# A change to a kernel

A Trainium2 kernel in raw Bass. Each change is traced through the code before it is run; then its result is given, and at the end why.

## The inputs

From the reference program:

~~~python
kernel_name = 'mk_gnn_resnorm_d1_gnn_r32_950bf6'
~~~

The reference program's inputs, by name, type and shape:

~~~text
x: float32 [50000, 128]
src: int32 [50000]
dst: int32 [50000]
edge_attr_3: float32 [50000, 3]
edge_weight: float32 [50000]
L0_gnn_W_up0: float32 [32, 32]
L0_gnn_W_up1: float32 [32, 32]
L0_gnn_mlp_w0: float32 [8, 64]
L0_gnn_mlp_b0: float32 [64]
L0_gnn_mlp_w1: float32 [64, 64]
L0_gnn_mlp_b1: float32 [64]
L0_gnn_mlp_w2: float32 [64, 128]
L0_gnn_mlp_b2: float32 [128]
L0_gnn_W_out0: float32 [64, 32]
L0_gnn_W_out1: float32 [64, 32]
~~~

## The kernel

This version passes the check below. Parts that the changes do not touch are left out, as marked.

~~~python
from contextlib import ExitStack
import concourse.bass as bass
from concourse import mybir
from concourse.alu_op_type import AluOpType as ALU
F32 = mybir.dt.float32
I32 = mybir.dt.int32
ACT = mybir.ActivationFunctionType
AX_X = mybir.AxisListType.X
P = 128
N = 50000
E = 50000
D = 128
MUL = 32
NB = 8
HID = 64
AVG = 16.0
EPS = 1e-5
G = 4
ROWE = G * P
UNITS = -(-E // ROWE)
FULL = E // ROWE
TILES = UNITS * G
PAIRS = UNITS // 2
LAG = 6
RING = 4
SRING = 8
STATS_AFTER = 4
NORM_AFTER = STATS_AFTER + 1
RATE = 3 / 4
FAR = 100.0
DENSE_FROM = 4
SPARE = (G + 1) * P
MIDW = 9 * MUL
ROWS = 13
CHUNK = P * ROWS
CHUNKS = N // CHUNK
REST = N - CHUNKS * CHUNK
PIECE = 625
PIECES = N // PIECE
PIECES_FIRST = 2
ROUNDS = 3
SSTEPS = 5 + 3 * ROUNDS
RSQRT_BITS = float(0x5f3759df)
assert UNITS % 2 == 0 and LAG <= SRING and (UNITS - 2) % SRING == 0 and UNITS <= P and FULL == UNITS - 1 and FULL >= 96
assert NORM_AFTER > STATS_AFTER and NORM_AFTER > RING // 2 and (UNITS - 2) % RING == 0 and CHUNKS % 2 == 0 and PIECES % 2 == 0 and N % PIECE == 0 and REST <= P
def bass_gnn(nc, x, src, dst, edge_vec, edge_len, W_up0, W_up1, w0, b0, w1, b1, w2, b2, W_out0, W_out1, out):
    acc = nc.dram_tensor("acc", (N + SPARE, D), F32, kind="Internal").ap()
    ctx = ExitStack()
    with ctx:
        def sb(name, shape, dt=F32):
            return ctx.enter_context(nc.sbuf_tensor(name, shape, dt))
        def psum(name, shape):
            return ctx.enter_context(nc.psum_tensor(name, shape, F32))
        def sem(name):
            return ctx.enter_context(nc.semaphore(name))
        ident = sb("ident", [P, P])
        backward = sb("backward", [P, P])
        earlier = sb("earlier", [P, P])
        dump_row = sb("dump_row", [P, G], I32)
        dump_rowf = sb("dump_rowf", [P, G])
        zeros = sb("zeros", [P, SPARE // P, D])
        minus_k = sb("minus_k", [P, NB])
        up_raw = sb("up_raw", [P, D])
        up = sb("up", [P, D])
        mlp0_raw = sb("mlp0_raw", [G * NB, 2, 2 * HID])
        mlp0 = sb("mlp0", [G * NB, 2, 2 * HID])
        mlp1 = sb("mlp1", [2 * HID, 2 * HID])
        mlp2 = sb("mlp2", [2 * HID, 2, D])
        start = sb("start", [HID, 2])
        bias0 = sb("bias0", [2 * HID, 1])
# ... lines 71 to 75 left out
        dst_raw = sb("dst_raw", [UNITS, G, P], I32)
        src_rawf = sb("src_rawf", [UNITS, G, P])
        dst_rawf = sb("dst_rawf", [UNITS, G, P])
        len_raw = sb("len_raw", [UNITS, G, P])
        vec_raw = sb("vec_raw", [UNITS, G, P, 3])
        low_raw = sb("low_raw", [UNITS, G])
        high_raw = sb("high_raw", [UNITS, G])
        low = sb("low", [1, UNITS, G])
        high = sb("high", [1, UNITS, G])
        meet = sb("meet", [1, UNITS, G * (G - 1) // 2])
        meet_too = sb("meet_too", [1, UNITS, G * (G - 1) // 2])
        piece_int = sb("piece_int", [1, UNITS], I32)
        pieces = sb("pieces", [1, UNITS])
        meet_unit = sb("meet_unit", [1, UNITS])
        by_index = sb("by_index", [1, PAIRS])
        scatter_orders = sb("scatter_orders", [1, UNITS], I32)
        least = [sb(f"least{k}", [1, 2 * P]) for k in range(2)]
        final_int = sb("final_int", [1, PAIRS], I32)
        rising = sb("rising", [1, PAIRS])
        final = sb("final", [1, 1 + PAIRS])
# ... lines 96 to 101 left out
        index = sb("index", [P, UNITS, 2, G], I32)
        vec_all = sb("vec_all", [P, TILES, 3])
        vec_sq = sb("vec_sq", [P, TILES, 3])
        norm = sb("norm", [P, TILES])
        len_all = sb("len_all", [P, TILES])
        beyond = sb("beyond", [P, TILES])
        len_clip = sb("len_clip", [P, TILES])
        basis_all = sb("basis_all", [P, TILES, NB])
        sender = sb("sender", [P, SRING, G, D])
        basis = sb("basis", [P, 2, G * NB])
        dst_now = sb("dst_now", [P, 2, G])
# ... lines 113 to 124 left out
        sumT = sb("sumT", [P, 2, G, 2, P])
        msg = sb("msg", [P, RING, G, D])
        total = sb("total", [P, 4, ROWS, D])
        normed = sb("normed", [P, 2, ROWS, D])
# ... lines 129 to 154 left out
        acc_init = [sem(f"acc_init{b}") for b in range(2)]
        spare_rows = sem("spare_rows")
        table_step = sem("table_step")
        scatter_tables = sem("scatter_tables")
        tables = sem("tables")
        dve_pre = sem("dve_pre")
        act_pre = sem("act_pre")
        dump_ready = sem("dump_ready")
        prepared = sem("prepared")
        directions_ready = sem("directions_ready")
        weights = sem("weights")
        zeroed = sem("zeroed")
        index_in = sem("index_in")
        pool_passed = sem("pool_passed")
        sp_passed = sem("sp_passed")
        gathered = [sem(f"gathered{b}") for b in range(2)]
        basis_staged = sem("basis_staged")
        basisT_ps = sem("basisT_ps")
        senderT_ps = sem("senderT_ps")
        dst_ps = sem("dst_ps")
        basisT_ready = sem("basisT_ready")
        senderT_ready = sem("senderT_ready")
        hid0_ps = sem("hid0_ps")
        hid0_ready = sem("hid0_ready")
        hid1_ps = sem("hid1_ps")
# ... lines 180 to 186 left out
        rowf_ready = sem("rowf_ready")
        dve_step = sem("dve_step")
        dve_step_dot = sem("dve_step_dot")
        wts_ready = sem("wts_ready")
        mid_ready = sem("mid_ready")
        sum_ps = [sem(f"sum_ps{r}") for r in range(2)]
        sum_ready = [sem(f"sum_ready{r}") for r in range(2)]
        msg_ps = sem("msg_ps")
        msg_ready = sem("msg_ready")
        scattered = [[sem(f"scattered{b}_{i}") for i in range(G)] for b in range(2)]
        total_in = [sem(f"total_in{b}") for b in range(2)]
        stat_step = sem("stat_step")
        shift_ready = sem("shift_ready")
        stats_ready = sem("stats_ready")
        normed_ready = sem("normed_ready")
        stored = [sem(f"stored{b}") for b in range(2)]
        block = ctx.enter_context(nc.Block())
        WEIGHT_DMAS = 1 + 3 + G + 2 + 2 + 4 + 1 + 4
        def load_edges(engine, arrays):
            for to, v, w in arrays:
                flat = v if w == 1 else v.rearrange("e c -> (e c)")
                rows = to[:, :, :].rearrange("r q p -> r (q p)") if w == 1 else to[:, :, :, :].rearrange("r q p c -> r (q p c)")
                engine.dma_start(rows[0:96, :], flat[0:96 * ROWE * w].rearrange("(r e) -> r e", r=96)
                                 ).then_inc(edges_in, 16)
            engine.wait_ge(cleared, 4)
            for to, v, w in arrays:
                flat = v if w == 1 else v.rearrange("e c -> (e c)")
                rows = to[:, :, :].rearrange("r q p -> r (q p)") if w == 1 else to[:, :, :, :].rearrange("r q p c -> r (q p c)")
                for r0, r1 in ((96, FULL), (FULL, UNITS)):
                    n = (min(E, r1 * ROWE) - r0 * ROWE) * w
                    engine.dma_start(rows[r0:r1, 0:n // (r1 - r0)],
                                     flat[r0 * ROWE * w:r0 * ROWE * w + n].rearrange("(r e) -> r e", r=r1 - r0)
                                     ).then_inc(edges_in, 16)
        def column(v):
            return v.rearrange("(k a) -> k a", a=1)
        def wide(a, axis, n):
            a = a.unsqueeze(axis)
            shape = list(a.shape)
            shape[axis] = n
            return a.broadcast_to(shape)
        def turns(a, w):
            return a.rearrange("p (j w) (q r) -> p w q j r", w=2, r=2)[:, w]
        def row_tiles(a, w):
            return a[:, w:w + 3:2, 0:UNITS].rearrange("p q (j r) -> p q j r", r=2)
        @block.sync
        def _(sp):
            load_edges(sp, [(dst_raw, dst, 1), (vec_raw, edge_vec, 3)])
            sp.wait_ge(zeroed, 1)
            sp.dma_start(acc[N:N + SPARE, :].rearrange("(p k) d -> p k d", p=P), zeros[:, :, :]).then_inc(spare_rows, 16)
            def copy(h, b, waits=True):
                if waits:
                    sp.wait_ge(acc_init[b], 16 * h)
                    sp.sem_inc(sp_passed, 1)
                rows = bass.ds(N - PIECE - (2 * h + b) * PIECE, PIECE)
                to, of = (a[rows, :].rearrange("n d -> (n d)").rearrange("(p f) -> p f", p=P) for a in (acc, x))
                sp.dma_start(to, of).then_inc(acc_init[b], 16)
            for k in range(PIECES_FIRST):
                copy(k // 2, k % 2, waits=k >= 2)
# ... lines 245 to 259 left out
            for h in range(2):
                for k in range(2):
                    w = W_out0 if h == 0 and k == 0 else W_out1
                    sp.dma_start(out_raw[2 * MUL * k:2 * MUL * (k + 1), h, MUL * k:MUL * (k + 1)], w
                                 ).then_inc(loaded, 16)
# ... lines 265 to 270 left out
            def load(h, b):
                c = 2 * h + b
                sp.wait_ge(stats_ready, c + 1)
                sp.wait_ge(normed_ready, c + 1)
                sp.dma_start(total[:, bass.ds(2 * (h % 2) + b, 1), :, :].rearrange("p b r d -> p (b r d)"),
                             acc[bass.ds(N - CHUNK - c * CHUNK, CHUNK), :].rearrange("(p r) d -> p (r d)", p=P)
                             ).then_inc(total_in[b], 16)
            def landed(j):
                for i in range(G):
                    sp.wait_ge(scattered[1][i], 16 * j + 16)
            def store(h, b):
                c = 2 * h + b
                sp.wait_ge(normed_ready, c + 5)
                sp.sem_inc(sp_passed, 1)
                sp.dma_start(out[bass.ds(N - CHUNK - c * CHUNK, CHUNK), :].rearrange("(p r) d -> p (r d)", p=P),
                             normed[:, b, :, :].rearrange("p r d -> p (r d)")).then_inc(stored[b], 16)
            def orders_of(at):
                order = sp.value_load(dense_orders[0:1, bass.ds(at, 1)], min_val=0, max_val=2 * CHUNKS - 2)
                return [(order // 4, b, (order // 2 if b else order) % 2) for b in range(2)]
            def pair(j, stores=True):
                if stores:
                    for h, b, now in orders_of(j + 1):
                        with sp.If(now):
                            store(h, b)
                for h, b, now in orders_of(j + NORM_AFTER):
                    with sp.If(now):
                        landed(j)
                        load(h, b)
            with sp.Fori(0, PAIRS - 1) as j:
                pair(j)
            pair(PAIRS - 1, stores=False)
            landed(PAIRS - 1)
            done = sp.value_load(done_count[0:1, 0:1], min_val=0, max_val=CHUNKS - 1)
            with sp.If(done % 2):
# ... lines 305 to 310 left out
            sp.wait_ge(normed_ready, CHUNKS + 1)
            sp.dma_start(total[0:REST, CHUNKS % 4, 0, :], acc[0:REST, :]).then_inc(total_in[0], 16)
            for b in range(2):
                sp.wait_ge(stored[b], 16 * (CHUNKS // 2 + 2 - b))
        @block.gpsimd
        def _(pool):
# ... lines 317 to 324 left out
            pool.memset(out_raw[:, :, :], 0.0).then_inc(consts, 1)
            for k in range(NB):
                pool.memset(minus_k[:, k:k + 1], float(-k))
            pool.memset(ident[:, :], 0.0)
            pool.memset(backward[:, :], 0.0)
            pool.iota(by_index[:, :], [[1, PAIRS]], base=0, channel_multiplier=0,
                      allow_small_or_imprecise_dtypes=True)
            pool.memset(final[:, :], 0.0)
            pool.memset(dense_orders[:, :], 0)
            for a in least:
                pool.memset(a[:, :], float(N))
            pool.memset(earlier[:, :], 1.0).then_inc(consts, 1)
            pool.wait_ge(consts, 2)
            pool.affine_select(out=ident[:, :], in_=ident[:, :], compare_op=ALU.not_equal, fill=1.0,
                               base=0, pattern=[[-1, P]], channel_multiplier=1).then_inc(consts, 1)
            pool.affine_select(out=backward[:, :], in_=backward[:, :], compare_op=ALU.not_equal, fill=1.0,
                               base=1 - UNITS, pattern=[[1, P]], channel_multiplier=1).then_inc(consts, 1)
            pool.affine_select(out=earlier[:, :], in_=earlier[:, :], compare_op=ALU.is_gt, fill=0.0,
                               base=0, pattern=[[-1, P]], channel_multiplier=1).then_inc(consts, 1)
            def gathers(u):
                if u >= 2:
                    pool.wait_ge(gathered[u % 2], 16 * G * (u // 2))
                if u >= SRING:
                    pool.wait_ge(senderT_ps, u - SRING + 1)
                for i in range(G):
                    pool.indirect_dma_start(sender[:, u % SRING, i, :], None, x,
                                            bass.IndirectOffsetOnAxis(ap=index[:, u, 0, i:i + 1], axis=0)
                                            ).then_inc(gathered[u % 2], 16)
            def scatters(v):
                c = v % 2
                order = pool.value_load(scatter_orders[0:1, v:v + 1], min_val=2, max_val=2 * PIECES - 1)
                pool.wait_ge(acc_init[0], 16 * (order // 4) + 16)
                pool.wait_ge(acc_init[1], 16 * ((order + 2) // 4))
                meets = order % 2
                pool.wait_ge(rows_ready, v + 1)
                pool.wait_ge(msg_ready, v + 1)
                if v >= 1:
                    for i in range(G):
                        pool.wait_ge(scattered[1 - c][i], 16 * ((v + 1) // 2))
                for i in range(G):
                    if i >= 1:
                        if v >= 2:
                            pool.wait_ge(scattered[c][i - 1], 16 * (v // 2) + 16 * meets)
                        else:
                            pool.wait_ge(scattered[c][i - 1], 16)
                    pool.sem_inc(pool_passed, 1)
                    pool.indirect_dma_start(acc, bass.IndirectOffsetOnAxis(ap=index[:, v, 1, i:i + 1], axis=0),
                                            msg[:, v % RING, i, :], None, compute_op=ALU.add
                                            ).then_inc(scattered[c][i], 16)
            pool.wait_ge(index_in, 1)
            for u in range(LAG):
                gathers(u)
            pool.wait_ge(spare_rows, 16)
            pool.wait_ge(scatter_tables, 1)
            for v in range(UNITS):
                if v + LAG < UNITS:
                    gathers(v + LAG)
                scatters(v)
        @block.tensor
        def _(pe):
            pe.wait_ge(consts, 5)
            pe.wait_ge(edges_f32, 1)
            pe.wait_ge(edges_in, 16 * 12)
            for a, to in ((src_rawf, ps_src), (dst_rawf, ps_dst), (len_raw, ps_len)):
                for q in range(G):
                    mm = pe.transpose(to[:, q, 0:UNITS], a[:, q, :], backward[0:UNITS, 0:UNITS])
                mm.then_inc(planes, 1)
            for c, to in enumerate(ps_vec):
                for q in range(G):
                    mm = pe.transpose(to[:, q, 0:UNITS], vec_raw[:, q, :, c], backward[0:UNITS, 0:UNITS])
                mm.then_inc(planes, 1)
            pe.wait_ge(tile_ends, 2)
            for a, to in ((low_raw, ps_low), (high_raw, ps_high)):
                for q in range(G):
                    mm = pe.transpose(to[0:1, q, 0:UNITS], a[:, q:q + 1], backward[0:UNITS, 0:UNITS])
                mm.then_inc(ends_ps, 1)
            pe.wait_ge(weights, 6)
# ... lines 402 to 405 left out
            def turn(u, k):
                b = k % 2
                pe.wait_ge(basis_staged, u + 1)
                if k >= 1:
                    pe.wait_ge(hid1_ready, u)
                pe.transpose(ps_hid[0:G * NB, 2, :], basis[:, b, :], ident[:, :]).then_inc(basisT_ps, 1)
                if k >= 1:
                    pe.wait_ge(same_ready, u)
                for i in range(G):
                    mm = pe.transpose(ps_dst[:, i, :], dst_now[:, b, i:i + 1].broadcast_to([P, P]), ident[:, :])
                mm.then_inc(dst_ps, 1)
                pe.wait_ge(gathered[b], u * (16 * G // 2) + 16 * G - 16 * G * b // 2)
                if k >= 1:
                    pe.wait_ge(senderT_ready, u)
                for i in range(G):
                    mm = pe.transpose(ps_sT[:, P * i:P * (i + 1)], sender[:, k % SRING, i, :], ident[:, :])
                mm.then_inc(senderT_ps, 1)
            def hidden0(u, k):
                b = k % 2
                pe.wait_ge(basisT_ready, u + 1)
                for q in range(2):
                    mm = pe.matmul(ps_hid[:, q, :], mlp0[:, q, :], basisT[:, b, :], start=True, stop=True)
                mm.then_inc(hid0_ps, 1)
            def hidden1(u, k):
                pe.wait_ge(hid0_ready, u + 1)
                pe.matmul(ps_hid[:, 2:4, :], mlp1[:, :], hid0[:, k % 2, :], start=True, stop=True
                          ).then_inc(hid1_ps, 1)
            def project_up(u, k):
                b = k % 2
                pe.wait_ge(senderT_ready, u + 1)
                if k >= 1:
                    pe.wait_ge(up_used, u)
                for i in range(G):
                    mm = pe.matmul(ps_up[:, i, :], senderT[:, b, P * i:P * (i + 1)], up[:, :], start=True, stop=True)
                mm.then_inc(up_ps, 1)
            def radial(u, k):
                b = k % 2
                pe.wait_ge(hid1_ready, u + 1)
                for i in range(G):
                    mm = pe.matmul(ps_wts[:, i, :], hid1[:, b, P * (i // 2):P * (i // 2 + 1)], mlp2[:, i % 2, :],
                                   start=True, stop=True)
                mm.then_inc(wts_ps, 1)
            def sums(v, k, r):
                b = k % 2
                if r == 0:
                    pe.wait_ge(mid_ready, v + 1)
                if k >= 1:
                    pe.wait_ge(sum_ready[r], v)
                for i in range(2):
                    for h in range(2):
                        mm = pe.matmul(ps_sum[r][:, i, h, :], mid[:, b, 2 * r + i, P * h:P * (h + 1)],
                                       same[:, b, 2 * r + i, :], start=True, stop=True)
                mm.then_inc(sum_ps[r], 1)
            def project_out(v, k):
                b = k % 2
                if k >= 1:
                    pe.wait_ge(msg_ready, v)
                for i in range(G):
                    if i % 2 == 0:
                        pe.wait_ge(sum_ready[i // 2], v + 1)
                    for h in range(2):
                        mm = pe.matmul(ps_msg[:, i, 2 * MUL * h:2 * MUL * (h + 1)], sumT[:, b, i, h, :],
                                       outw[:, h, :], start=True, stop=True)
                mm.then_inc(msg_ps, 1)
            def unit(u, k, following=True, tail=False):
# ... lines 471 to 479 left out
                if not tail:
                    radial(u, k)
                if following and not tail:
                    turn(u + 1, k + 1)
                if k >= 1:
                    project_out(u - 1, k - 1)
            turn(0, 0)
            for u in range(SRING):
                unit(u, u)
            with pe.Fori(1, (UNITS - 2) // SRING) as j:
                for k in range(SRING):
                    unit(SRING * j + k, SRING + k)
            unit(UNITS - 2, UNITS - 2)
            unit(UNITS - 1, UNITS - 1, following=False)
            unit(UNITS, UNITS, tail=True)
        @block.scalar
        def _(act):
            load_edges(act, [(src_raw, src, 1), (len_raw, edge_len, 1)])
            for b in range(2):
                act.dma_start(start[:, b:b + 1], column(b0)).then_inc(stored[b], 16)
            len_units = len_all[:, :].rearrange("p (v i) -> p v i", i=G)
            vec_units = vec_all[:, :, :].rearrange("p (v i) c -> p v i c", i=G)
            for k, (a, to) in enumerate([(ps_len, len_units)] + [(ps_vec[c], vec_units[:, :, :, c]) for c in range(3)]):
                act.wait_ge(planes, 3 + k)
                for w in range(2):
                    mm = act.copy(turns(to, w), row_tiles(a, w))
                mm.then_inc(act_planes, 1)
            act.wait_ge(dve_pre, 3)
            for k in range(NB):
                mm = act.activation(basis_all[:, :, k], len_clip[:, :], ACT.Square, scale=float(NB - 1),
# ... lines 510 to 519 left out
            for k in range(4):
                for h in range(2):
                    rows = slice(MUL * k, MUL * (k + 1))
                    y = 3 ** 0.5 if k == 2 or (k == 0 and h == 1) else 1.0
                    mm = act.mul(outw[rows, h, :], out_raw[rows, h, :], by * y)
                mm.then_inc(weights, 1)
            def stage(u, k):
                b = k % 2
                act.copy(basis[:, b, :].rearrange("p (i k) -> p i k", k=NB), basis_all[:, bass.ds(u * G, G), :])
                act.copy(dst_now[:, b, :], dst_all[:, bass.ds(u, 1), :].rearrange("p v i -> p (v i)")
                         ).then_inc(basis_staged, 1)
            def sums_out(v, k, r):
                b = k % 2
                act.wait_ge(sum_ps[r], v + 1)
                act.copy(sumT[:, b, 2 * r:2 * r + 2, :, :], ps_sum[r][:, :, :, :]).then_inc(sum_ready[r], 1)
            def msg_out(v, k):
                b = k % 2
                act.wait_ge(msg_ps, v + 1)
                slot = bass.ds(v % RING, 1)
                if k >= RING:
                    for i in range(G):
                        act.wait_ge(scattered[b][i], 8 * (v - b) - 8 * RING + 16)
                act.copy(msg[:, slot, :, 0:MUL].rearrange("p s i k -> p (s i) k"), ps_msg[:, :, 0:MUL])
                act.copy(msg[:, slot, :, MUL:D].rearrange("p s i (k c) -> p (s i) c k", c=3),
                         ps_msg[:, :, MUL:D].rearrange("p i (c k) -> p i c k", c=3)).then_inc(msg_ready, 1)
            def turned(u, k, stage_next=True):
                b = k % 2
                act.wait_ge(basisT_ps, u + 1)
                act.copy(basisT[:, b, :], ps_hid[0:G * NB, 2, :]).then_inc(basisT_ready, 1)
                act.wait_ge(senderT_ps, u + 1)
                act.copy(senderT[:, b, :], ps_sT[:, :]).then_inc(senderT_ready, 1)
                if stage_next:
                    stage(u + 2, k)
            def silu0(u, k):
                act.wait_ge(hid0_ps, u + 1)
                act.activation(hid0[:, k % 2, :], ps_hid[:, 0:2, :].rearrange("p q e -> p (q e)"), ACT.Silu,
                               bias=bias0[:, :]).then_inc(hid0_ready, 1)
            def unit(u, k, tail=False, meanwhile=None):
# ... lines 558 to 568 left out
                if meanwhile is not None:
                    meanwhile()
                if not tail and not (isinstance(u, int) and u + 1 >= UNITS):
                    turned(u + 1, k + 1, stage_next=not isinstance(u, int) or u + 3 < UNITS)
                if k >= 1:
# ... lines 574 to 578 left out
            def normalise(h, b, part, rows=ROWS, parts=P, store=False):
                c = 2 * h + b
                if part == 0:
                    act.wait_ge(shift_ready, c + 1)
                    act.wait_ge(stored[b], 16 * h + 16)
                quarter = bass.ds(2 * (h % 2) + b, 1)
                half = (rows + 1) // 2
                for r in (range(half, rows) if part else range(half)):
                    mm = act.activation(normed[0:parts, b, r, :],
                                        total[0:parts, quarter, r, :].rearrange("p b d -> p (b d)"), ACT.Identity,
                                        scale=rstd[0:parts, b, r:r + 1], bias=shift[0:parts, b, r:r + 1])
                if part == 0 and rows > 1:
                    return
                mm.then_inc(normed_ready, 1)
                if not store:
                    return
                act.wait_ge(normed_ready, c + 5)
                if parts == P:
                    to = out[bass.ds(N - CHUNK - c * CHUNK, CHUNK), :].rearrange("(p r) d -> p (r d)", p=P)
                    act.dma_start(to, normed[:, b, :, :].rearrange("p r d -> p (r d)")).then_inc(stored[b], 16)
                else:
                    act.dma_start(out[0:parts, :], normed[0:parts, b, 0, :]).then_inc(stored[b], 16)
            def pair(j, k):
                order = act.value_load(dense_orders[0:1, bass.ds(j, 1)], min_val=0, max_val=2 * CHUNKS - 2)
                for part in range(2):
                    def dense():
                        for b in range(2):
                            with act.If((order // 2 if b else order) % 2):
                                normalise(order // 4, b, part)
                    unit(2 * j + part, k + part, meanwhile=dense)
            stage(0, 0)
            stage(1, 1)
            turned(0, 0)
            first = RING // 2 + 1
            for u in range(2 * first):
                unit(u, u)
# ... lines 615 to 623 left out
                    normalise(done // 2, 1, part, store=True)
            with act.If(CHUNKS - 1 - done):
                with act.Fori((done + 1) // 2, CHUNKS // 2) as h:
                    for b in range(2):
                        for part in range(2):
                            normalise(h, b, part, store=True)
            normalise(CHUNKS // 2, 0, 0, 1, REST, store=True)
        @block.vector
        def _(dve):
            dve.memset(zeros[:, :, :], 0.0).then_inc(zeroed, 1)
            dve.wait_ge(edges_in, 16 * 12)
            dve.tensor_copy(src_rawf[:, :, :], src_raw[:, :, :])
            dve.tensor_copy(dst_rawf[:, :, :], dst_raw[:, :, :]).then_inc(edges_f32, 1)
            dve.wait_ge(edges_f32, 1)
            dve.tensor_reduce(low_raw[:, :], dst_rawf[:, :, :], AX_X, ALU.min).then_inc(tile_ends, 1)
            dve.tensor_reduce(high_raw[:, :], dst_rawf[:, :, :], AX_X, ALU.max).then_inc(tile_ends, 1)
            dve.wait_ge(planes, 1)
            for w in range(2):
                mm = dve.tensor_copy(turns(index[:, 0:UNITS, 0, :], w), row_tiles(ps_src, w))
# ... lines 643 to 647 left out
            for w in range(2):
                dve.tensor_scalar(turns(low[:, :, :], w), row_tiles(ps_high[0:1, :, :], w), -1.0, float(N - 1),
                                  ALU.mult, ALU.add)
                mm = dve.tensor_scalar(turns(high[:, :, :], w), row_tiles(ps_low[0:1, :, :], w), -1.0, float(N - 1),
                                       ALU.mult, ALU.add)
            mm.then_inc(prepared, 1)
            dve.wait_ge(act_planes, 4)
# ... lines 655 to 659 left out
            dve.wait_ge(act_planes, 4)
            dve.tensor_scalar(len_clip[:, :], len_all[:, :], 0.0, 1.0, ALU.max, ALU.min).then_inc(dve_pre, 1)
            dve.tensor_scalar(beyond[:, :], len_all[:, :], 1.0, FAR, ALU.is_gt, ALU.mult).then_inc(dve_pre, 1)
            dve.wait_ge(dve_pre, 2)
            dve.tensor_tensor(len_clip[:, :], len_clip[:, :], beyond[:, :], ALU.add).then_inc(dve_pre, 1)
            dve.tensor_tensor(vec_sq[:, :, :], vec_all[:, :, :], vec_all[:, :, :], ALU.mult).then_inc(dve_pre, 1)
            dve.wait_ge(dve_pre, 4)
            dve.tensor_reduce(norm[:, :], vec_sq[:, :, :], AX_X, ALU.add).then_inc(dve_pre, 1)
            def directions():
                dve.wait_ge(act_pre, 3)
                dve.tensor_scalar(norm[:, :], norm[:, :], 1e-12, None, ALU.add).then_inc(dve_pre, 1)
                dve.wait_ge(dve_pre, 6)
                dve.reciprocal(norm[:, :], norm[:, :]).then_inc(dve_pre, 1)
                dve.wait_ge(dve_pre, 7)
                dve.tensor_tensor(vec_all[:, :, :], vec_all[:, :, :], wide(norm[:, :], 2, 3), ALU.mult
                                  ).then_inc(directions_ready, 1)
                dve.wait_ge(directions_ready, 1)
            steps = [0]
            def link(ins):
                steps[0] += 1
                ins.then_inc(table_step, 1)
                dve.wait_ge(table_step, steps[0])
            def make_scatter_orders():
                at = 0
                for apart in range(1, G):
                    n = G - apart
                    dve.tensor_tensor(meet[:, :, at:at + n], high[:, :, 0:n], low[:, :, apart:G], ALU.is_ge)
                    mm = dve.tensor_tensor(meet_too[:, :, at:at + n], high[:, :, apart:G], low[:, :, 0:n], ALU.is_ge)
                    at += n
                link(mm)
                link(dve.tensor_tensor(meet[:, :, :], meet[:, :, :], meet_too[:, :, :], ALU.mult))
                link(dve.tensor_reduce(meet_unit[:, :], meet[:, :, :], AX_X, ALU.max))
                link(dve.tensor_reduce(pieces[:, :], high[:, :, :], AX_X, ALU.max))
                link(dve.tensor_scalar(piece_int[:, :], pieces[:, :], -(PIECE - 1) / 2, 1.0 / PIECE, ALU.add, ALU.mult))
                link(dve.tensor_copy(pieces[:, :], piece_int[:, :]))
                link(dve.tensor_scalar(pieces[:, :], pieces[:, :], 1.0, float(PIECES - 1), ALU.max, ALU.min))
                dve.scalar_tensor_tensor(out=scatter_orders[:, :], in0=pieces[:, :], scalar=2.0, in1=meet_unit[:, :],
                                         op0=ALU.mult, op1=ALU.add).then_inc(scatter_tables, 1)
            def make_dense_orders():
                link(dve.tensor_reduce(least[0][:, 0:UNITS], low[:, :, :], AX_X, ALU.min))
                link(dve.tensor_copy(least[1][:, 0:UNITS], least[0][:, 1:UNITS + 1]))
                now, reach = 1, 1
                link(dve.tensor_scalar(least[0][:, 0:UNITS], least[1][:, 0:UNITS], float(N), None, ALU.min))
                now = 0
                while reach < UNITS:
                    link(dve.tensor_tensor(least[1 - now][:, 0:UNITS], least[now][:, 0:UNITS],
                                           least[now][:, reach:UNITS + reach], ALU.min))
                    now, reach = 1 - now, 2 * reach
                by_pair = least[now][:, 0:UNITS].rearrange("p (j b) -> p j b", b=2)[:, :, 1]
                link(dve.tensor_scalar(final_int[:, :], by_pair, -(CHUNK - 1) / 2, 1.0 / CHUNK, ALU.add, ALU.mult))
                link(dve.tensor_copy(rising[:, :], final_int[:, :]))
                link(dve.tensor_scalar(rising[:, :], rising[:, :], float(CHUNKS - 1), None, ALU.min))
                link(dve.memset(rising[:, 0:DENSE_FROM], 0.0))
                link(dve.scalar_tensor_tensor(out=least[0][:, P:P + PAIRS], in0=by_index[:, :], scalar=-RATE,
                                              in1=rising[:, :], op0=ALU.mult, op1=ALU.add))
                now, reach = 0, 1
                while reach < PAIRS:
                    link(dve.tensor_tensor(least[1 - now][:, P:P + PAIRS], least[now][:, P:P + PAIRS],
                                           least[now][:, P - reach:P + PAIRS - reach], ALU.min))
                    now, reach = 1 - now, 2 * reach
                link(dve.scalar_tensor_tensor(out=least[now][:, P:P + PAIRS], in0=by_index[:, :], scalar=RATE,
                                              in1=least[now][:, P:P + PAIRS], op0=ALU.mult, op1=ALU.add))
                link(dve.tensor_scalar(final_int[:, :], least[now][:, P:P + PAIRS], -0.4, None, ALU.add))
                link(dve.tensor_copy(final[:, 1:1 + PAIRS], final_int[:, :]))
                for k, after in enumerate((0, STATS_AFTER, NORM_AFTER)):
                    dve.tensor_copy(done_count[:, k:k + 1], final[:, PAIRS - after:PAIRS - after + 1])
                link(dve.tensor_tensor(fresh[:, :], final[:, 1:1 + PAIRS], final[:, 0:PAIRS], ALU.subtract))
                link(dve.tensor_scalar(rising[:, :], final[:, 1:1 + PAIRS], -1.0, 0.0, ALU.add, ALU.max))
                link(dve.tensor_scalar(final_int[:, :], rising[:, :], -0.5, 0.5, ALU.add, ALU.mult))
                link(dve.tensor_copy(half_chunk[:, :], final_int[:, :]))
                link(dve.scalar_tensor_tensor(out=rising[:, :], in0=half_chunk[:, :], scalar=-2.0, in1=rising[:, :],
                                              op0=ALU.mult, op1=ALU.add))
                link(dve.scalar_tensor_tensor(out=fresh[:, :], in0=rising[:, :], scalar=1.0, in1=fresh[:, :],
                                              op0=ALU.add, op1=ALU.mult))
                dve.scalar_tensor_tensor(out=dense_orders[:, NORM_AFTER:NORM_AFTER + PAIRS], in0=half_chunk[:, :],
                                         scalar=4.0, in1=fresh[:, :], op0=ALU.mult, op1=ALU.add).then_inc(tables, 1)
                dve.wait_ge(tables, 1)
            make_scatter_orders()
# ... lines 738 to 751 left out
            def receiver_rows(u, k, step):
                b = k % 2
                if step == 0:
                    dve.wait_ge(counted, u + 1)
                    dve.scalar_tensor_tensor(out=rowf[:, b, :], in0=count[:, b, :], scalar=1.0,
                                             in1=gap_all[:, bass.ds(u, 1), :].rearrange("p v i -> p (v i)"),
                                             op0=ALU.min, op1=ALU.mult).then_inc(rowf_ready, 1)
                else:
                    dve.wait_ge(rowf_ready, u + 1)
                    dve.tensor_tensor(index[:, bass.ds(u, 1), 1, :].rearrange("p s i -> p (s i)"),
                                      rowf[:, b, :], dst_all[:, bass.ds(u, 1), :].rearrange("p v i -> p (v i)"),
                                      ALU.add).then_inc(rows_ready, 1)
            def products(u, k):
# ... lines 765 to 770 left out
                dve.wait_ge(up_ps, u + 1)
                dve.tensor_tensor(pj, v, wide(y, 3, MUL), ALU.mult).then_inc(dve_step, 1)
                receiver_rows(u, k, 0)
                dve.wait_ge(dve_step, 2 * u + 1)
# ... lines 775 to 791 left out
            def unit(u, k, following=True):
                products(u, k)
                if following:
                    equal_receivers(u + 1, k + 1)
            def moments(h, b, rows=ROWS, parts=P):
                c = 2 * h + b
                quarter = bass.ds(2 * (h % 2) + b, 1)
                dve.wait_ge(total_in[b], 16 * h + 16)
                for r in range(rows):
                    mm = dve.bn_stats(stats[0:parts, r, :], total[0:parts, quarter, r, :].rearrange("p b d -> p (b d)"))
                mm.then_inc(stats_ready, 1)
            def statistics(h, b, rows=ROWS, parts=P):
# ... lines 804 to 814 left out
                dve.scalar_tensor_tensor(out=gs, in0=hg, scalar=0.25, in1=hg, op0=ALU.mult, op1=ALU.mult)
                dve.tensor_scalar(vr, vr, 1.0 / D, EPS, ALU.mult, ALU.add).then_inc(stat_step, 1)
                dve.wait_ge(stat_step, step + 2)
                dve.tensor_tensor(vr, vr, gs, ALU.add).then_inc(stat_step, 1)
# ... lines 819 to 821 left out
                dve.wait_ge(normed_ready, c + 3)
                dve.tensor_scalar(rs.bitcast(I32), bt, -1.0, RSQRT_BITS, ALU.mult, ALU.add).then_inc(stat_step, 1)
                for k in range(ROUNDS):
                    dve.wait_ge(stat_step, step + 5 + 3 * k)
                    dve.tensor_tensor(gs, rs, rs, ALU.mult).then_inc(stat_step, 1)
                    dve.wait_ge(stat_step, step + 6 + 3 * k)
                    dve.scalar_tensor_tensor(out=gs, in0=gs, scalar=-0.5, in1=vr, op0=ALU.mult, op1=ALU.mult
# ... lines 829 to 835 left out
            def pair(j, k, last=False):
                order = dve.value_load(dense_orders[0:1, bass.ds(j + NORM_AFTER - STATS_AFTER, 1)], min_val=0,
                                       max_val=2 * CHUNKS - 2)
                for part in range(2):
                    unit(2 * j + part, k + part, following=part == 0 or not last)
                    for b in range(2):
                        with dve.If((order // 2 if b else order) % 2):
                            (statistics if part else moments)(order // 4, b)
# ... lines 844 to 862 left out
_INS = ['x', 'src', 'dst', 'edge_attr_3', 'edge_weight', 'L0_gnn_W_up0', 'L0_gnn_W_up1', 'L0_gnn_mlp_w0',
        'L0_gnn_mlp_b0', 'L0_gnn_mlp_w1', 'L0_gnn_mlp_b1', 'L0_gnn_mlp_w2', 'L0_gnn_mlp_b2', 'L0_gnn_W_out0',
        'L0_gnn_W_out1']
def kernel(**inputs):
# ... lines 867 to 872 left out
    for name in _INS:
        a = _np.ascontiguousarray(inputs[name])
        arrays[f"in_{name}_dram"] = a
        args.append(nc.dram_tensor(f"in_{name}_dram", a.shape, _mybir.dt.from_np(a.dtype), kind="ExternalInput").ap())
    args.append(nc.dram_tensor("out_0_dram", (N, D), F32, kind="ExternalOutput").ap())
# ... lines 878 to 881 left out
~~~

## The check

Each version is built for the chip and then run in the instruction-level simulator with its race detector on. The run must end, and the outputs must be finite and agree with the reference within bounds. A version can fail by a data race, a semaphore race, a deadlock, NaN or inf, wrong values, a read of memory that it has not written, or a refusal by the build. The simulator fills memory that was never written with NaN and refuses most reads of bytes that still belong to an earlier tile.

## Change 1, to the kernel above

~~~diff
--- before.py
+++ after.py
@@ -22,6 +22,7 @@
 TILES = UNITS * G
 PAIRS = UNITS // 2
 LAG = 6
+BATCH = 2
 RING = 4
 SRING = 8
 STATS_AFTER = 4
@@ -41,7 +42,7 @@
 ROUNDS = 3
 SSTEPS = 5 + 3 * ROUNDS
 RSQRT_BITS = float(0x5f3759df)
-assert UNITS % 2 == 0 and LAG <= SRING and (UNITS - 2) % SRING == 0 and UNITS <= P and FULL == UNITS - 1 and FULL >= 96
+assert UNITS % 2 == 0 and LAG <= SRING and UNITS % BATCH == 0 and LAG % BATCH == 0 and (UNITS - 2) % SRING == 0 and UNITS <= P and FULL == UNITS - 1 and FULL >= 96
 assert NORM_AFTER > STATS_AFTER and NORM_AFTER > RING // 2 and (UNITS - 2) % RING == 0 and CHUNKS % 2 == 0 and PIECES % 2 == 0 and N % PIECE == 0 and REST <= P
 def bass_gnn(nc, x, src, dst, edge_vec, edge_len, W_up0, W_up1, w0, b0, w1, b1, w2, b2, W_out0, W_out1, out):
     acc = nc.dram_tensor("acc", (N + SPARE, D), F32, kind="Internal").ap()
@@ -58,7 +59,7 @@
         earlier = sb("earlier", [P, P])
         dump_row = sb("dump_row", [P, G], I32)
         dump_rowf = sb("dump_rowf", [P, G])
-        zeros = sb("zeros", [P, SPARE // P, D])
+        zeros = sb("zeros", [P, D])
         minus_k = sb("minus_k", [P, NB])
         up_raw = sb("up_raw", [P, D])
         up = sb("up", [P, D])
@@ -82,8 +83,8 @@
         high_raw = sb("high_raw", [UNITS, G])
         low = sb("low", [1, UNITS, G])
         high = sb("high", [1, UNITS, G])
-        meet = sb("meet", [1, UNITS, G * (G - 1) // 2])
-        meet_too = sb("meet_too", [1, UNITS, G * (G - 1) // 2])
+        meet = sb("meet", [1, 2, TILES])
+        meet_too = sb("meet_too", [1, 2, TILES])
         piece_int = sb("piece_int", [1, UNITS], I32)
         pieces = sb("pieces", [1, UNITS])
         meet_unit = sb("meet_unit", [1, UNITS])
@@ -225,14 +226,14 @@
             shape[axis] = n
             return a.broadcast_to(shape)
         def turns(a, w):
-            return a.rearrange("p (j w) (q r) -> p w q j r", w=2, r=2)[:, w]
+            return a.rearrange("p (j w) (r q) -> p w q j r", w=2, r=2)[:, w]
         def row_tiles(a, w):
             return a[:, w:w + 3:2, 0:UNITS].rearrange("p q (j r) -> p q j r", r=2)
         @block.sync
         def _(sp):
             load_edges(sp, [(dst_raw, dst, 1), (vec_raw, edge_vec, 3)])
             sp.wait_ge(zeroed, 1)
-            sp.dma_start(acc[N:N + SPARE, :].rearrange("(p k) d -> p k d", p=P), zeros[:, :, :]).then_inc(spare_rows, 16)
+            sp.dma_start(acc[N + G * P:N + SPARE, :], zeros[:, :]).then_inc(spare_rows, 16)
             def copy(h, b, waits=True):
                 if waits:
                     sp.wait_ge(acc_init[b], 16 * h)
@@ -277,7 +278,7 @@
                              ).then_inc(total_in[b], 16)
             def landed(j):
                 for i in range(G):
-                    sp.wait_ge(scattered[1][i], 16 * j + 16)
+                    sp.wait_ge(scattered[1][i], 16 * j + 32)
             def store(h, b):
                 c = 2 * h + b
                 sp.wait_ge(normed_ready, c + 5)
@@ -331,6 +332,7 @@
                       allow_small_or_imprecise_dtypes=True)
             pool.memset(final[:, :], 0.0)
             pool.memset(dense_orders[:, :], 0)
+            pool.memset(meet[:, :, :], 0.0)
             for a in least:
                 pool.memset(a[:, :], float(N))
             pool.memset(earlier[:, :], 1.0).then_inc(consts, 1)
@@ -341,45 +343,49 @@
                                base=1 - UNITS, pattern=[[1, P]], channel_multiplier=1).then_inc(consts, 1)
             pool.affine_select(out=earlier[:, :], in_=earlier[:, :], compare_op=ALU.is_gt, fill=0.0,
                                base=0, pattern=[[-1, P]], channel_multiplier=1).then_inc(consts, 1)
+            def landed(n):
+                return scattered[n // G % 2][n % G], 16 * (n // G // 2) + 32
             def gathers(u):
-                if u >= 2:
-                    pool.wait_ge(gathered[u % 2], 16 * G * (u // 2))
                 if u >= SRING:
                     pool.wait_ge(senderT_ps, u - SRING + 1)
                 for i in range(G):
+                    if u >= 1:
+                        pool.wait_ge(gathered[(u - 1) % 2], 16 * G * ((u - 1) // 2) + 16 * (i + 1))
                     pool.indirect_dma_start(sender[:, u % SRING, i, :], None, x,
                                             bass.IndirectOffsetOnAxis(ap=index[:, u, 0, i:i + 1], axis=0)
                                             ).then_inc(gathered[u % 2], 16)
             def scatters(v):
-                c = v % 2
                 order = pool.value_load(scatter_orders[0:1, v:v + 1], min_val=2, max_val=2 * PIECES - 1)
                 pool.wait_ge(acc_init[0], 16 * (order // 4) + 16)
                 pool.wait_ge(acc_init[1], 16 * ((order + 2) // 4))
                 meets = order % 2
                 pool.wait_ge(rows_ready, v + 1)
                 pool.wait_ge(msg_ready, v + 1)
-                if v >= 1:
-                    for i in range(G):
-                        pool.wait_ge(scattered[1 - c][i], 16 * ((v + 1) // 2))
-                for i in range(G):
-                    if i >= 1:
-                        if v >= 2:
-                            pool.wait_ge(scattered[c][i - 1], 16 * (v // 2) + 16 * meets)
-                        else:
-                            pool.wait_ge(scattered[c][i - 1], 16)
+                for i in range(G):
+                    n = G * v + i
+                    if n >= 3:
+                        pool.wait_ge(*landed(n - 3))
+                    for of in (n - 2, n - 1) if i == 0 else (n - 1,):
+                        if of >= 0:
+                            to, count_after = landed(of)
+                            pool.wait_ge(to, count_after - 16 + 16 * meets)
                     pool.sem_inc(pool_passed, 1)
                     pool.indirect_dma_start(acc, bass.IndirectOffsetOnAxis(ap=index[:, v, 1, i:i + 1], axis=0),
                                             msg[:, v % RING, i, :], None, compute_op=ALU.add
-                                            ).then_inc(scattered[c][i], 16)
+                                            ).then_inc(scattered[v % 2][i], 16)
             pool.wait_ge(index_in, 1)
             for u in range(LAG):
                 gathers(u)
             pool.wait_ge(spare_rows, 16)
             pool.wait_ge(scatter_tables, 1)
-            for v in range(UNITS):
-                if v + LAG < UNITS:
-                    gathers(v + LAG)
-                scatters(v)
+            for b in range(2):
+                for i in range(G):
+                    pool.wait_ge(scattered[b][i], 16)
+            for v in range(0, UNITS, BATCH):
+                for u in range(v + LAG, min(v + LAG + BATCH, UNITS)):
+                    gathers(u)
+                for u in range(v, v + BATCH):
+                    scatters(u)
         @block.tensor
         def _(pe):
             pe.wait_ge(consts, 5)
@@ -497,6 +503,11 @@
             load_edges(act, [(src_raw, src, 1), (len_raw, edge_len, 1)])
             for b in range(2):
                 act.dma_start(start[:, b:b + 1], column(b0)).then_inc(stored[b], 16)
+            act.wait_ge(zeroed, 1)
+            for b in range(2):
+                for i in range(G):
+                    act.dma_start(acc[bass.ds(N + i * P + b * (P // 2), P // 2), :], zeros[0:P // 2, :]
+                                  ).then_inc(scattered[b][i], 16)
             len_units = len_all[:, :].rearrange("p (v i) -> p v i", i=G)
             vec_units = vec_all[:, :, :].rearrange("p (v i) c -> p v i c", i=G)
             for k, (a, to) in enumerate([(ps_len, len_units)] + [(ps_vec[c], vec_units[:, :, :, c]) for c in range(3)]):
@@ -538,7 +549,7 @@
                 slot = bass.ds(v % RING, 1)
                 if k >= RING:
                     for i in range(G):
-                        act.wait_ge(scattered[b][i], 8 * (v - b) - 8 * RING + 16)
+                        act.wait_ge(scattered[b][i], 8 * (v - b) - 8 * RING + 32)
                 act.copy(msg[:, slot, :, 0:MUL].rearrange("p s i k -> p (s i) k"), ps_msg[:, :, 0:MUL])
                 act.copy(msg[:, slot, :, MUL:D].rearrange("p s i (k c) -> p (s i) c k", c=3),
                          ps_msg[:, :, MUL:D].rearrange("p i (c k) -> p i c k", c=3)).then_inc(msg_ready, 1)
@@ -630,7 +641,7 @@
             normalise(CHUNKS // 2, 0, 0, 1, REST, store=True)
         @block.vector
         def _(dve):
-            dve.memset(zeros[:, :, :], 0.0).then_inc(zeroed, 1)
+            dve.memset(zeros[:, :], 0.0).then_inc(zeroed, 1)
             dve.wait_ge(edges_in, 16 * 12)
             dve.tensor_copy(src_rawf[:, :, :], src_raw[:, :, :])
             dve.tensor_copy(dst_rawf[:, :, :], dst_raw[:, :, :]).then_inc(edges_f32, 1)
@@ -680,15 +691,18 @@
                 ins.then_inc(table_step, 1)
                 dve.wait_ge(table_step, steps[0])
             def make_scatter_orders():
-                at = 0
-                for apart in range(1, G):
-                    n = G - apart
-                    dve.tensor_tensor(meet[:, :, at:at + n], high[:, :, 0:n], low[:, :, apart:G], ALU.is_ge)
-                    mm = dve.tensor_tensor(meet_too[:, :, at:at + n], high[:, :, apart:G], low[:, :, 0:n], ALU.is_ge)
-                    at += n
+                lo, hi = (a[:, :, :].rearrange("p v i -> p (v i)") for a in (low, high))
+                for apart in range(1, 3):
+                    n = TILES - apart
+                    dve.tensor_tensor(meet[:, apart - 1, apart:TILES], hi[:, 0:n], lo[:, apart:TILES], ALU.is_ge)
+                    mm = dve.tensor_tensor(meet_too[:, apart - 1, apart:TILES], hi[:, apart:TILES], lo[:, 0:n], ALU.is_ge)
                 link(mm)
-                link(dve.tensor_tensor(meet[:, :, :], meet[:, :, :], meet_too[:, :, :], ALU.mult))
-                link(dve.tensor_reduce(meet_unit[:, :], meet[:, :, :], AX_X, ALU.max))
+                for apart in range(1, 3):
+                    mm = dve.tensor_tensor(meet[:, apart - 1, apart:TILES], meet[:, apart - 1, apart:TILES],
+                                           meet_too[:, apart - 1, apart:TILES], ALU.mult)
+                link(mm)
+                link(dve.tensor_tensor(meet[:, 0, :], meet[:, 0, :], meet[:, 1, :], ALU.max))
+                link(dve.tensor_reduce(meet_unit[:, :], meet[:, 0, :].rearrange("p (v i) -> p v i", i=G), AX_X, ALU.max))
                 link(dve.tensor_reduce(pieces[:, :], high[:, :, :], AX_X, ALU.max))
                 link(dve.tensor_scalar(piece_int[:, :], pieces[:, :], -(PIECE - 1) / 2, 1.0 / PIECE, ALU.add, ALU.mult))
                 link(dve.tensor_copy(pieces[:, :], piece_int[:, :]))
~~~

### Trace

1. Hunks in order.
 - `BATCH = 2` and its asserts.
 - `zeros` shrinks to [P, D].
 - `meet`, `meet_too` become [1, 2, TILES].
 - `turns` splits the slot axis as (r q) instead of (q r).
 - sync zeroes only `acc[N + G*P : N + SPARE]`, and `landed` adds 32 instead of 16.
 - Pool memsets `meet`; `gathers` throttles per i on `gathered`; `scatters` waits on the tile three back and, through `meets`, on the tiles one and two back; initial waits of 16 on every `scattered`; loop in batches.
 - ScalarE issues eight zeroing DMAs that increment `scattered`; `msg_out` adds 32.
 - DVE: `zeros` memset and a new `make_scatter_orders`.

2. Sizes. E = 50000 and ROWE = 512 give UNITS = 98, FULL = 97, TILES = 392, PAIRS = 49. 98 % 2 = 0, 6 % 2 = 0, and 96 % 8 = 0, so the asserts hold. `zeros` falls from 2560 to 512 bytes per partition. `meet` and `meet_too` go from 98*6*4 = 2352 to 2*392*4 = 3136 bytes each. Net: 2048 saved against 1568 added, so space does not grow.

3. `turns`. Before, unit 2j+w held slot 2q+r; now slot 2r+q. The view is still p, q, j, r with sizes matching `row_tiles`; only the strides of q and r exchange (1 and 2). Printed users (index, low, high, len, vec) all go through it. `dst_all` is filled in left-out lines and is taken to use it likewise. The result is a permutation of tiles inside a unit, with the same shape for each engine.

4. Zeroing. Does every spare row get written before a scatter adds to it? ScalarE writes `N + i*P + b*64`, 64 rows, for i in 0..3 and b in 0..1: rows N to N+511. Sync writes N+512 to N+639 from [128, 128]. Both wait `zeroed` 1, which the first DVE instruction increments. Pool waits `spare_rows` 16 and all eight `scattered[b][i]` at 16 before any scatter. Each of those semaphores has exactly one DMA in flight then, so 16 is its full count. The semaphores are nonzero when Pool first increments them. The Trainium skill asks for a DMA semaphore dedicated to one use and zero at first use; here the first DMA use is ScalarE's, at zero, and `stored` is already split between two issuers in the same way. That closes it, with some doubt over mixing the two descriptor generators.

5. Scatter counts. `landed(n)` for n = 4v+i is 16*(v//2)+32. For v = 0 that is 32 = 16 (zeroing) + 16. For v = 97: 16*48+32 = 800 = 16 + 49*16. Right. sync `landed(48)`: 16*48+32 = 800. `msg_out` at v = 4, b = 0: 32 - 32 + 32 = 32, the end of unit 0; at v = 5, b = 1: also 32. All agree.

6. Does sync's `landed(j)` still cover unit 2j, now that the wait for the whole previous unit is gone? The last tile of unit 2j+1 is n = 8j+7. Tiles 8j+4, 8j+5, 8j+6 waited on 8j+1, 8j+2, 8j+3, and 8j+3 waited on 8j. All were passed before 8j+7 was issued, so `scattered[1][3]` carries them.

7. Scatters in flight together: n, n-1, n-2 at most. Could two share rows of `acc`? Dump rows go by slot i, and three consecutive tiles have three different slots; n-4 was waited by n-1. For real rows, `meet` at distances 1 and 2 is computed over the flattened tiles: hi[0:n] >= lo[apart:] times the mirrored test, stored at the later tile, and `meet_unit` takes the maximum over the unit. With meets = 1, i = 0 waits n-2 and n-1, and i = 1 waits n-1, with n-2 waited one trip earlier. With meets = 0 the wait is count_after - 16, which tile of-8 has already fulfilled. Disjoint ranges then hold the order. At v = 0: n = 0 waits nothing; n = 1 waits `scattered[0][0]` for 16 or 32. Sound.

8. `meet` bytes. Pool zeroes all of it before the `consts` increment on `earlier`; PE waits `consts` 5 before `planes`, and DVE waits `planes` before the table work. Elements [0,0], [1,0], [1,1] stay zero. `meet_too` is read only at apart:TILES, where it was written. The multiplies follow `link(mm)`, the maximum follows another link, and the reduction another. Range stays 2*79+1 = 159 = max_val.

9. Deadlock through BATCH? At v = 2, gathers(9) waits `senderT_ps` 2, that is turn(1), before scatters(2). In general gathers(v+7) waits turn(v-1), which needs messages only from units near v-5, and those need `msg` slots of scatters near v-9, already issued. No cycle.

10. `gathers`. Old lines: four gathers per unit increment `gathered[u % 2]`, and the only Pool wait was `16 * G * (u // 2)`, a full unit. New: `pool.wait_ge(gathered[(u - 1) % 2], 16 * G * ((u - 1) // 2) + 16 * (i + 1))`. Are its values tied to one increment? u = 1, i = 0: wait `gathered[0]` >= 16. Gathers (0,0) to (0,3) were all issued with no wait between them, all four raising `gathered[0]`. Nothing orders their completion: the Trainium skill says nothing orders DMAs across the 16 engines, and that when DMAs in flight share a semaphore, early engine completions of the later ones can fill the count. So 16, 32 and 48 can each be met by any mix of the four. Only i = 3, at 64, is definite.

11. Does it recur? u = 2, i = 0: wait `gathered[1]` >= 16. (1,0) to (1,3) were issued behind `gathered[0]` 16, 32, 48, 64, and none waited on another of unit 1. The same holds at u = 97, i = 0: base 64*48 = 3072, wait 3088.

12. Does data depend on it? `sender` slots are guarded by `senderT_ps`, and PE waits the full count. Unit u's increments begin only after (u-1, 3) waited unit u-2's full 64, so PE's own wait stays definite. The partial waits are only a throttle, so values would remain right. They are still waits that different increments can meet, which the check names as a failure. The passing code gives each scatter slot its own semaphore and waits for `gathered` only at whole units.

13. Weighing: scatter order, counts, zeroing and the meet tables hold. The one fault is the partial waits on `gathered`, met at u = 1, i = 0, before any scatter, on every schedule. The forecast is a semaphore race; the remaining doubt is whether the detector takes gathers of one queue as ordered, in which case the version would pass.

Verdict before the run: it fails with a semaphore race (chance of passing: 35 in 100).

### Result

The version failed with a semaphore race.

~~~text
SemaphoreRace: Pool (I-582) waits for semaphore $125 gathered0 >= 16, which can be met by Pool (I-570) (incremented it to 16) and also by Pool (I-579) (incremented it to 64): on hardware the wait may pass after either.
~~~

## Trying a fix

Steps 10 and 11 found it: the message's wait, `gathered0 >= 16`, is Pool's at u = 1, i = 0, with increments to 16 and 64 from unit 0's gathers. A repair needs one semaphore per gather slot, and PE must wait on all four.

~~~diff
--- before.py
+++ after.py
@@ -169,5 +169,5 @@
         pool_passed = sem("pool_passed")
         sp_passed = sem("sp_passed")
-        gathered = [sem(f"gathered{b}") for b in range(2)]
+        gathered = [[sem(f"gathered{b}_{i}") for i in range(G)] for b in range(2)]
         basis_staged = sem("basis_staged")
         basisT_ps = sem("basisT_ps")
@@ -351,8 +351,8 @@
                 for i in range(G):
                     if u >= 1:
-                        pool.wait_ge(gathered[(u - 1) % 2], 16 * G * ((u - 1) // 2) + 16 * (i + 1))
+                        pool.wait_ge(gathered[(u - 1) % 2][i], 16 * ((u - 1) // 2) + 16)
                     pool.indirect_dma_start(sender[:, u % SRING, i, :], None, x,
                                             bass.IndirectOffsetOnAxis(ap=index[:, u, 0, i:i + 1], axis=0)
-                                            ).then_inc(gathered[u % 2], 16)
+                                            ).then_inc(gathered[u % 2][i], 16)
             def scatters(v):
                 order = pool.value_load(scatter_orders[0:1, v:v + 1], min_val=2, max_val=2 * PIECES - 1)
@@ -421,5 +421,6 @@
                     mm = pe.transpose(ps_dst[:, i, :], dst_now[:, b, i:i + 1].broadcast_to([P, P]), ident[:, :])
                 mm.then_inc(dst_ps, 1)
-                pe.wait_ge(gathered[b], u * (16 * G // 2) + 16 * G - 16 * G * b // 2)
+                for i in range(G):
+                    pe.wait_ge(gathered[b][i], 8 * (u - b) + 16)
                 if k >= 1:
                     pe.wait_ge(senderT_ready, u)
~~~

Gather (u, i) now shares its semaphore only with (u-2, i), whose completion Pool awaited before issuing (u-1, i). Each count therefore has one source. PE's count is 16 for units 0 and 1 and 768 + 16 = 784 for unit 97. Six more semaphores are needed, and the left-out lines likely do not name `gathered`. The main remaining risk is a fault in the scatter order or the dump rows that the early stop hid; the counts recounted there hold. Chance of passing: 80 in 100.

The patched version stopped with an error in the simulator.

~~~text
RuntimeError: Attempt to update semaphore #160 scattered0_0 in software dma but it must start at 0 and instead its value is 16
~~~

### A second try, on top of the first

The first try's fault is gone, and one that it hid now shows. The message says that a software DMA, which is one issued from Pool, must first update `scattered0_0` at 0 but found 16. The 16 comes from ScalarE's `act.dma_start` of `zeros` with `.then_inc(scattered[b][i], 16)`. Pool waits for 16 on all eight semaphores, then issues its first scatter on that value, so each would fail likewise. Step 4 judged this safe by `stored`, whose printed DMAs all come from SP and ScalarE. A repair needs Pool's first DMA on every `scattered` to find 0. Issuing the zeroing from Pool does that and keeps each count. A separate semaphore would drop the base of 16 and turn waits with `meets` 0 in units 0 and 1 into waits for 0.

~~~diff
--- before.py
+++ after.py
@@ -374,4 +374,9 @@
                                             msg[:, v % RING, i, :], None, compute_op=ALU.add
                                             ).then_inc(scattered[v % 2][i], 16)
+            pool.wait_ge(zeroed, 1)
+            for b in range(2):
+                for i in range(G):
+                    pool.dma_start(acc[bass.ds(N + i * P + b * (P // 2), P // 2), :], zeros[0:P // 2, :]
+                                   ).then_inc(scattered[b][i], 16)
             pool.wait_ge(index_in, 1)
             for u in range(LAG):
@@ -505,9 +510,4 @@
             for b in range(2):
                 act.dma_start(start[:, b:b + 1], column(b0)).then_inc(stored[b], 16)
-            act.wait_ge(zeroed, 1)
-            for b in range(2):
-                for i in range(G):
-                    act.dma_start(acc[bass.ds(N + i * P + b * (P // 2), P // 2), :], zeros[0:P // 2, :]
-                                  ).then_inc(scattered[b][i], 16)
             len_units = len_all[:, :].rearrange("p (v i) -> p v i", i=G)
             vec_units = vec_all[:, :, :].rearrange("p (v i) c -> p v i c", i=G)
~~~

Pool's zeroing DMA now meets each `scattered` at 0 and lifts it to 16, and later increments come from Pool as well. The existing waits for 16 still precede the first scatter, and 32 to 800 stay right. `zeroed` comes from the first DVE instruction, so the new wait closes no cycle. The risks are a simulator rule about plain and indirect DMAs sharing a semaphore, and a scatter fault still hidden, since no scatter has yet completed. Chance of passing: 77 in 100.

The patched version passed the check.

The run confirms both patches together; the patched version was not run on a chip. They cure both faults and keep the change, though zeroing leaves ScalarE for Pool and Pool's gathers now first wait for `zeroed`. That left-out lines do not name `gathered` was a guess. "only with (u-2, i)": every unit of u's parity shares `gathered[u % 2][i]`.

## Why change 1 failed

A wait on a partial count of DMA increments is definite only if every increment that it does not count is ordered after the wait or after the increments that it counts. The DMA page of the Trainium skill gives the ground: nothing orders DMAs across the 16 engines, and DMAs in flight that share a semaphore can fill its count. Before the change, Pool waited for `16 * G * (u // 2)`, whole units only, which no part of a unit could meet.

The second fault has its own rule: a semaphore that Pool's software DMAs raise must be at 0 when the first of them uses it. The second message states it, and the same page of the skill says 0 at first DMA use. Before the change, only Pool's scatters raised `scattered`, from 0.

On a chip the early pass at `gathered` would only loosen a throttle: PE waited for the full unit count and `senderT_ps` guards the `sender` slots, so by the code no data would be wrong.

The trace in hindsight. The forecast was right, and step 10 decided it, naming the same wait, semaphore and value as the message.

Three steps contain false words. Step 4: "That closes it, with some doubt" is false: the doubt over mixing the two generators was the second fault. It rested on `stored`, which says nothing of Pool's software DMAs. Step 13 repeats the slip in "The one fault" and in counting the zeroing among what holds.

Step 7: "n-4 was waited by n-1" is right, but "count_after - 16, which tile of-8 has already fulfilled" fails for tiles 0 to 7, where the 16 comes from the zeroing DMA.

Step 9's "gathers(v+7) waits turn(v-1)" is right: with u = v+7 the wait is `senderT_ps` v, which is turn(v-1).

`turns` for `dst_all` in step 3 rested on left-out lines. The patched version keeps the batching, the meet tables and the three-back scatter wait, so its pass bears them out together on the inputs of the check, none of them tested alone.

To carry over. When a wait on a whole batch of DMAs sharing one semaphore is split into partial counts, check whether the DMAs of that batch can be in flight together; if so, each partial count can be met by any of them. When a semaphore is given a new first user, check that Pool's first DMA on it still finds 0.
